# A change to a kernel

A Trainium2 kernel in raw Bass for eight cores. Each change is traced through the code before it is run; then its result is given, and at the end why.

## The inputs

From the reference program:

~~~python
kernel_name = 'mk_seq_preln_d1_jaxref_2048_0d474c'
def setup_inputs(seed: int = 0):
    np.random.seed(seed)
    _w = jnp.asarray
    def _L0_attn_setup():
        import jax, jax.numpy as jnp
        import numpy as np
        HID = 2048
        EXPAND = 2
        INTER = EXPAND * HID
        NH = 64
        HD = 64
        NG = 8
        SS = 128
        CK = 4
        CH = 256
        EPS = 1e-06
        CONV_DIM = INTER + 2 * NG * SS
        PROJ = INTER + CONV_DIM + NH
        B_SZ, SEQ = (2, 2048)
        def segment_sum(x):
            T = x.shape[-1]
            x = jnp.repeat(x[..., None], T, axis=-1)
            x = jnp.where(jnp.tril(jnp.ones((T, T), dtype=bool), k=-1), x, 0.0)
            s = jnp.cumsum(x, axis=-2)
            return jnp.where(jnp.tril(jnp.ones((T, T), dtype=bool), k=0), s, -jnp.inf)
        key = jax.random.key(seed)
        ks = jax.random.split(key, 6)
        sc = 0.02
        return {'input_states': jax.random.normal(ks[0], (B_SZ, SEQ, HID), dtype=jnp.float32), 'in_proj_w': jax.random.normal(ks[1], (HID, PROJ), dtype=jnp.float32) * sc, 'conv_w': jax.random.normal(ks[2], (CK, 1, CONV_DIM), dtype=jnp.float32) * sc, 'conv_b': jnp.zeros((CONV_DIM,), dtype=jnp.float32), 'dt_bias': jnp.ones((NH,), dtype=jnp.float32), 'A_log': jnp.log(jnp.arange(1, NH + 1, dtype=jnp.float32)), 'D': jnp.ones((NH,), dtype=jnp.float32), 'norm_w': jnp.ones((INTER,), dtype=jnp.float32), 'out_proj_w': jax.random.normal(ks[3], (INTER, HID), dtype=jnp.float32) * sc}
    _L0_attn_in = _L0_attn_setup()
    def _L0_ffn_setup():
        import jax, jax.numpy as jnp
        import numpy as np
        D_MODEL = 2048
        D_EXPERT = 8192
        EPS = 1e-08
        def ternary_quant(w):
            scale = jnp.mean(jnp.abs(w)) + EPS
            q = jnp.clip(jnp.round(w / scale), -1.0, 1.0) * scale
            return w + jax.lax.stop_gradient(q - w)
        key = jax.random.key(seed)
        k_x, k_up, k_gate, k_down = jax.random.split(key, 4)
        std_in = 1.0 / np.sqrt(D_MODEL)
        std_exp = 1.0 / np.sqrt(D_EXPERT)
        return {'x': jax.random.normal(k_x, (4, 2048, D_MODEL), dtype=jnp.float32), 'W_up': jax.random.normal(k_up, (D_EXPERT, D_MODEL), dtype=jnp.float32) * std_in, 'W_gate': jax.random.normal(k_gate, (D_EXPERT, D_MODEL), dtype=jnp.float32) * std_in, 'W_down': jax.random.normal(k_down, (D_MODEL, D_EXPERT), dtype=jnp.float32) * std_exp}
    _L0_ffn_in = _L0_ffn_setup()
    _d = {
        "L0_attn_input_states": _L0_attn_in["input_states"],
        "L0_attn_in_proj_w": _L0_attn_in["in_proj_w"],
        "L0_attn_conv_w": _L0_attn_in["conv_w"],
        "L0_attn_conv_b": _L0_attn_in["conv_b"],
        "L0_attn_dt_bias": _L0_attn_in["dt_bias"],
        "L0_attn_A_log": _L0_attn_in["A_log"],
        "L0_attn_D": _L0_attn_in["D"],
        "L0_attn_norm_w": _L0_attn_in["norm_w"],
        "L0_attn_out_proj_w": _L0_attn_in["out_proj_w"],
        "L0_ffn_W_up": _L0_ffn_in["W_up"],
        "L0_ffn_W_gate": _L0_ffn_in["W_gate"],
        "L0_ffn_W_down": _L0_ffn_in["W_down"],
    }
    _x0 = _d["L0_attn_input_states"]
    _d["L0_attn_input_states"] = jax.random.normal(jax.random.fold_in(jax.random.key(seed), 1), (8, 2048, 2048), dtype=_x0.dtype)
    del _x0
    return _d
~~~

## The kernel

This version passes the check below. Parts that the changes do not touch are left out, as marked.

~~~python
import numpy as np
import ml_dtypes
import concourse.bass as bass
import concourse.mybir as mybir
from contextlib import ExitStack
from concourse.bass_utils import run_bass_kernel_spmd
F32 = mybir.dt.float32
BF16 = mybir.dt.bfloat16
AF = mybir.ActivationFunctionType
ALU = mybir.AluOpType
AX = mybir.AxisListType
T = 2048
DM = 2048
INTER = 4096
NH, HDIM, NG, SSZ = 64, 64, 8, 128
CONV_DIM = 6144
PROJ = 10304
# ... lines 18 to 23 left out
def make_consts():
# ... lines 25 to 34 left out
    st = np.zeros((128, 128), np.float32)
# ... lines 36 to 38 left out
class K:
# ... lines 40 to 42 left out
    def sb(self, name, cols, dt, rows=128):
# ... lines 44 to 46 left out
    def vb(self, kb, cols):
        o = int(kb * 512)
        return self.M[:, o:o + cols]
    def vf(self, kb, cols):
        return self.vb(kb, 2 * cols).bitcast(F32)
    def build(self):
        nc = self.nc
        inp = lambda n, s, d=F32: nc.dram_tensor(n, list(s), d, kind="ExternalInput").ap()
        scr = lambda n, s, d: nc.dram_tensor(n, list(s), d, kind="Internal").ap()
        self.x_in = inp("x", (T, DM))
        self.wps = inp("wps", (80, 128, 2048))
        self.wdt_in = inp("wdt", (128, 1024))
# ... lines 59 to 62 left out
        self.M = self.sb("arena", 204 * 512, BF16)
        const_in = [
# ... lines 65 to 74 stand in the diff
        c, src = {}, {}
        for n, w, d, r, kb in const_in:
            if kb is None:
                c[n] = self.sb("c_" + n, w, d, r)[:, :]
            else:
                c[n] = self.vb(kb, w) if d == BF16 else self.vf(kb, w)
            if n not in src:
                src[n] = inp(n, (r, w), d)
            self.consts.append((c[n], src[n]))
        self.c = c
# ... lines 85 to 104 stand in the diff
        self.pt = [self.pb[6].bitcast(BF16), self.pb[7].bitcast(BF16)]
        self.s_phase = self.sem("phase_done")
        self.declare()
        with nc.Block() as blk:
            @blk.tensor
# ... lines 110 to 117 stand in the diff
                self.pe_ffn(e)
            @blk.vector
# ... lines 120 to 127 stand in the diff
                self.dve_ffn(e)
            @blk.scalar
            def _(e):
# ... lines 131 to 138 stand in the diff
                self.act_ffn(e)
            @blk.gpsimd
# ... lines 141 to 147 stand in the diff
                self.pool_ffn(e)
            @blk.sync
# ... lines 150 to 156 stand in the diff
                self.sp_out(e)
                self.sp_ffn(e)
        self.ctx.close()
        return nc
    def join(self, e):
        self.phase += 1
        e.drain().then_inc(self.s_phase, 1)
# ... lines 164 to 169 stand in the diff
        self.s_vl = s("vector_job_landed")
        self.s_vjob = s("vector_job_done")
        self.s_wow = s("wo_written")
        self.s_jd = [s(f"down_job_landed{i}") for i in range(4)]
        self.s_djob = s("down_job_done")
        self.s_red = s("sums_reduced")
# ... lines 176 to 184 stand in the diff
        self.s_lnevA = s("ln1_evicted_scalar")
        self.s_wdt = s("wdt_landed")
        self.s_dtV = s("dt_vector_step")
        self.s_dtA = s("dt_scalar_step")
        self.s_dtP = s("dt_matmul_done")
        self.s_tab = s("decay_tables_written")
# ... lines 191 to 200 left out
        self.s_dmm = s("decay_exponents_done")
        self.s_sm = [s("decay_rows_landed0"), s("decay_rows_landed1")]
# ... lines 203 to 242 left out
        self.s_ow = [s(f"out_written{i}") for i in range(4)]
        self.s_gram = s("y_squares_done")
# ... lines 245 to 322 stand in the diff
        return self.feats()[:, j, :]
    def feats(self):
        return self.vb(112, 9216).rearrange("p (j c) -> p j c", j=6)
    def gates(self):
        return self.vb(130, 6144).rearrange("p (j c) -> p j c", j=4)
# ... lines 328 to 330 left out
    def acc(self, v):
        return self.vf(148.25 + 2.0625 * (v % 2), 514)
    def at(self, kb, q, cols):
        w = cols * 2 / 1024
        return self.vb(kb + w * (q % 2), cols)
# ... lines 336 to 343 left out
    def mov(self, q):
        return self.at(169, q, 1024)
    def stat(self, q):
        return self.at(173, q, 128)
# ... lines 348 to 367 left out
    def hg(self, k, q):
        o = 384 * (q // 16 % 2) + 128 * k + q % 16 * 8
        return self.vf(193, 768)[:, o:o + 8]
# ... lines 371 to 374 left out
    def slabs_of(self, hf):
        return range(5 * hf, 5 * hf + 5)
    def steps_of(self, m, hf):
        return [(i, q) for i, q in enumerate(range(4 * m - 5 + 2 * hf, 4 * m - 3 + 2 * hf))
                if 0 <= q < 128]
    def pos(self, q):
        return q * 128 % 1536
# ... lines 382 to 394 stand in the diff
                     start=True, stop=True).then_inc(self.s_dtP, 1)
        for b in range(2):
# ... lines 397 to 403 stand in the diff
    def dve_dt(self, e):
# ... lines 405 to 410 stand in the diff
                        ).then_inc(self.s_dtV, 1)
        e.wait_ge(self.s_dtA, 3)
        e.scalar_tensor_tensor(self.t2, self.t1, 0.0, self.t2, ALU.max, ALU.add
                               ).then_inc(self.s_dtV, 1)
        e.wait_ge(self.s_dtV, 2)
        e.tensor_tensor(h16(self.t1), h16(self.t2),
# ... lines 417 to 424 stand in the diff
        e.wait_ge(self.s_dtV, 5)
# ... lines 426 to 438 stand in the diff
        e.wait_ge(self.s_dtP, 4)
# ... lines 440 to 447 stand in the diff
                e.wait_ge(self.s_spt, 1)
            else:
                e.wait_ge(self.s_dtA, 3 + k)
            e.dma_start(out=self.tab_s.transpose([2, 1, 0, 3])[k],
                        in_=self.tabs[k].rearrange("p (g c) -> p g c", g=8)).then_inc(self.s_tab, 16)
        for k in (3, 0, 1, 2):
            if k == 3:
                e.wait_ge(self.s_dtA, 7)
# ... lines 456 to 470 stand in the diff
                ahead = dict(self.steps_of(m, hf + 1))
# ... lines 472 to 477 stand in the diff
                        self.pe_x2(e, steps[0])
                    if 2 <= i < 4 and i - 2 in ahead:
# ... lines 480 to 482 left out
    def pe_slab(self, e, m, j):
# ... lines 484 to 491 left out
        for k in range(16):
            mm = e.matmul(self.pb[n % 3], w[:, k * 128:(k + 1) * 128],
                          self.xlnT()[:, k, tb * 512:(tb + 1) * 512],
                          start=(k == 0), stop=(k == 15))
        mm.then_inc(self.s_dn, 1)
    def tr_bank(self):
        return self.pb[3].bitcast(BF16)
    def scores(self):
        return self.pb[3][:, 320:448]
    def pe_x1(self, e, m, q):
# ... lines 502 to 505 left out
        for j in range(5):
            e.transpose(self.tr_bank()[:, j * 128:(j + 1) * 128], self.feat(j)[:, p:p + 128],
                        self.c["ident_b"])
# ... lines 509 to 514 stand in the diff
        for b in range(2):
            e.matmul(self.pb[4 + b].rearrange("p (h l) -> p h l", h=4), self.c["ident_b"],
                     self.c["mask_neg"].unsqueeze(1).broadcast_to([128, 4, 128]),
                     start=True, stop=False)
        for b in range(2):
            mm = e.matmul(self.pb[4 + b], self.stat(q), self.mov(q)[:, b * 512:(b + 1) * 512],
                          start=False, stop=True)
        mm.then_inc(self.s_dmm, 1)
    def pe_x2(self, e, q):
# ... lines 524 to 528 left out
        e.matmul(self.pb[6], self.c["ident_b"],
# ... lines 530 to 533 left out
        for h in range(8):
            y = self.pb[6][:, (h // 2) * 128:(h // 2 + 1) * 128]
            mm = e.matmul(y, self.hsdt(q)[:, h * 128:(h + 1) * 128],
                          self.Mbuf(q)[:, h * 128:(h + 1) * 128], start=False,
                          stop=(c == 0 and h == 7))
            if c:
                mm = e.matmul(y, self.Spad(q)[:, h * 128:(h + 1) * 128],
                              self.Chbuf(q)[:, h * 128:(h + 1) * 128], start=False,
                              stop=(h == 7))
        mm.then_inc(self.s_y, 1)
# ... lines 544 to 546 left out
        e.matmul(self.pb[7], self.btm(q), self.hsdec(q), start=True, stop=True
                 ).then_inc(self.s_x2, 1)
    def dve_fused(self, e):
        for i in range(2):
            e.memset(self.hsdt(i), 0.0)
# ... lines 552 to 557 stand in the diff
                steps = dict(self.steps_of(m, hf))
                v = 6 * m + 3 * hf
# ... lines 560 to 572 left out
                    self.dve_m(e, steps[1])
                if 0 in steps:
# ... lines 575 to 580 stand in the diff
                    self.dve_conv(e, v + 2)
                last = steps.get(1)
# ... lines 583 to 591 left out
    def dve_conv(self, e, v):
# ... lines 593 to 595 left out
        for i, k in enumerate((0, 2, 3)):
            if i:
                e.wait_ge(self.s_cv, 4 * v + i)
            e.scalar_tensor_tensor(a[:, lo:hi], x[:, lo + k:hi + k], self.cw(v, k), a[:, lo:hi],
                                   ALU.mult, ALU.add).then_inc(self.s_cv, 1)
# ... lines 601 to 604 left out
    def dve_tr(self, e, q):
# ... lines 606 to 611 left out
        e.tensor_tensor(self.hsdt_heads(q),
                        self.tr_bank()[:, 0:512].rearrange("p (a x d) -> p a x d", a=4, x=2),
                        self.hg(0, q).rearrange("p (a x) -> p a x", a=4).unsqueeze(3)
                        .broadcast_to([128, 4, 2, 64]), ALU.mult).then_inc(self.s_trd, 1)
    def dve_ch(self, e, q):
# ... lines 617 to 619 left out
        e.tensor_tensor(h8(self.Chbuf(q)), h8(self.eac(q)),
                        self.feat(5)[:, p:p + 128].unsqueeze(1).broadcast_to([128, 8, 128]),
                        ALU.mult).then_inc(self.s_ch, 1)
# ... lines 623 to 629 left out
    def dve_y(self, e, q):
# ... lines 631 to 635 left out
        e.tensor_tensor(self.yf(q).rearrange("p (j l) -> p j l", j=4),
                        self.pb[6].rearrange("p (j l) -> p j l", j=4),
                        self.gates()[:, :, p:p + 128], ALU.mult).then_inc(self.s_yev, 1)
# ... lines 639 to 641 left out
        if c:
            e.wait_ge(self.s_smul, q - q // 16 * 2)
            e.wait_ge(self.s_scast, self.n_upd(q - 1))
            e.tensor_add(self.S32(), self.Stmp(), self.pb[7]).then_inc(self.s_sadd, 1)
        else:
            if q:
                e.wait_ge(self.s_scast, self.n_upd(q - 1))
# ... lines 649 to 690 stand in the diff
        return self.vf((104, 196, 200)[i % 3], 1024)
    def job_out(self, i):
        return self.vb((104, 196, 200)[i % 3], 1024)
    def wo_half(self, dram, w):
        return dram[w // 2 * 128:w // 2 * 128 + 128, w % 2 * 1024:w % 2 * 1024 + 1024]
    def sum_col(self, t, half):
        o = 128 * (t % 2) + t // 2 * 2 + half
        return self.sums[:, o:o + 1]
    def load_job(self, e, i):
        n, k = divmod(i, 3)
        if n >= 64:
            return
        if k == 2 and n:
            e.wait_ge(self.s_wow, 16 * n)
        elif n:
            e.wait_ge(self.s_job, i - 2)
        src = self.wo_half(self.wo, n) if k == 2 else self.wtile(2 * n + k)[:, 0:1024]
        e.dma_start(out=self.job_buf(i), in_=src).then_inc(self.s_jl[k], 16)
    def act_job(self, e, i):
        n, k = divmod(i, 3)
        e.wait_ge(self.s_jl[k], 16 * (n + 1))
        if k < 2:
            e.activation(self.job_out(i), self.job_buf(i), AF.Abs,
                         accum_out=self.sum_col(2 * n + k, 0)).then_inc(self.s_job, 1)
        else:
            e.activation(self.job_out(i), self.job_buf(i), AF.Identity,
                         scale=self.c["nwcol"][:, n // 2:n // 2 + 1]).then_inc(self.s_job, 1)
    def store_wo(self, e, i):
        e.wait_ge(self.s_job, i + 1)
        e.dma_start(out=self.wo_half(self.wo_b, i // 3), in_=self.job_out(i)
                    ).then_inc(self.s_wow, 16)
    def dve_job(self, e, q):
        e.wait_ge(self.s_vl, 16 * (q + 1))
        e.tensor_reduce(self.sum_col(q, 1), self.vf(108, 1024), axis=AX.X, op=ALU.add,
                        apply_absolute_value=True).then_inc(self.s_vjob, 1)
    def load_dve_job(self, e, q):
        if q:
            e.wait_ge(self.s_vjob, q)
        e.dma_start(out=self.vf(108, 1024), in_=self.wtile(q)[:, 1024:2048]).then_inc(self.s_vl, 16)
    def act_evict(self, e, v, n):
# ... lines 731 to 735 left out
        e.activation(self.xc(v)[:, 3:515], self.pb[n % 3], AF.Copy).then_inc(self.s_rel, 1)
        e.wait_ge(self.s_rel, n + 1)
        e.activation(self.acc(v)[:, lo:hi], self.xc(v)[:, lo + 1:hi + 1], AF.Identity,
                     scale=self.cw(v, 1), bias=self.c["convb"][:, s:s + 1]).then_inc(self.s_tap, 1)
# ... lines 740 to 761 left out
    def act_exp(self, e, q):
        e.wait_ge(self.s_dmm, q + 2)
        if q >= 2:
            e.wait_ge(self.s_m, q - 1)
        e.activation(self.Ebuf(q), self.P[:, 2048:3072], AF.Exp).then_inc(self.s_exp, 1)
    def act_state(self, e, q):
# ... lines 768 to 770 left out
        e.activation(self.Spad(q + 1).rearrange("p (a x d) -> p a x d", a=4, x=4)[:, :, 0:4:3, :],
                     self.S32().rearrange("p (a x d) -> p a x d", a=4, x=2), AF.Copy
                     ).then_inc(self.s_scast, 1)
    def load_w(self, e, s):
# ... lines 775 to 786 stand in the diff
                    if i == 0:
                        self.pool_smult(e, q)
# ... lines 789 to 791 left out
                if m % 4 == 3 and m < 32:
                    for j in self.slabs_of(hf):
# ... lines 794 to 797 left out
    def pool_step(self, e, m, q):
# ... lines 799 to 802 left out
        e.tensor_tensor(self.dhs(q).rearrange("p (j l) -> p j l", j=4),
                        self.feats()[:, 0:4, p:p + 128],
                        self.c["dcol"][:, 4 * g:4 * g + 4].unsqueeze(2).broadcast_to([128, 4, 128]),
                        ALU.mult).then_inc(self.s_dh, 1)
        e.wait_ge(self.s_trd, 3 * q + 3)
        self.wait_tables(e, q)
        e.tensor_tensor(self.hsdec(q).rearrange("p (a x d) -> p a x d", a=4, x=2),
                        self.hsdt_heads(q),
                        self.hg(1, q).rearrange("p (a x) -> p a x", a=4).unsqueeze(3)
                        .broadcast_to([128, 4, 2, 64]), ALU.mult).then_inc(self.s_hdec, 1)
    def pool_smult(self, e, q):
# ... lines 814 to 818 left out
        e.tensor_tensor(self.Stmp().rearrange("p (h d) -> p h d", h=8),
                        self.S32().rearrange("p (h d) -> p h d", h=8),
                        self.hg(2, q).unsqueeze(2).broadcast_to([128, 8, 64]),
                        ALU.mult).then_inc(self.s_smul, 1)
    def sp_fused(self, e):
        self.load_tables(e, 0)
        for i in range(2):
# ... lines 826 to 831 stand in the diff
            if q < 127:
                self.load_dve_job(e, q + 1)
# ... lines 834 to 846 left out
    def load_tables(self, e, g):
        e.dma_start(out=self.vf(193, 768)[:, 384 * (g % 2):384 * (g % 2) + 384],
                    in_=self.tab_s[g].rearrange("p k c -> p (k c)")).then_inc(self.s_tg[g % 2], 16)
    def load_decays(self, e, q):
# ... lines 851 to 868 stand in the diff
    def yn_buf(self, tt):
        return self.vb(176 + 8 * (tt % 2), 4096)
    def xr_buf(self, tt):
        return self.vf(160 + 8 * (tt % 2), 2048)
    def xl2(self):
        return self.vb(192, 2048)
    def xT(self):
        return self.vb(128, 16384).rearrange("p (t k c) -> p t k c", t=8, k=16)
# ... lines 877 to 890 left out
        for tt in range(16):
# ... lines 892 to 902 left out
    def pe_out_mm(self, e, u, k):
        tt, db = divmod(u, 4)
        y = self.yn_buf(tt)[:, k * 128:(k + 1) * 128]
        mm = e.matmul(self.pb[u % 5], y, self.wo_slab(k)[:, db * 512:(db + 1) * 512],
                      start=(k == 0), stop=(k == 31))
        if k == 31:
            mm.then_inc(self.s_omm, 1)
        if db == 0:
            mm = e.matmul(self.gram(tt), y, y, start=(k == 0 and tt != 1),
                          stop=(k == 31 and tt != 0))
            if k == 31:
                mm.then_inc(self.s_gram, 1)
# ... lines 915 to 939 left out
    def pe_ln2_transpose(self, e, tt, banks):
        e.wait_ge(self.s_oxl, tt + 1)
        for k in range(16):
            tr = e.transpose(banks[k // 8][:, (k % 8) * 128:(k % 8 + 1) * 128],
                             self.xl2()[:, k * 128:(k + 1) * 128], self.c["ident_b"])
            if k % 8 == 7:
                tr.then_inc(self.s_otr, 1)
    def dve_out(self, e):
        st = self.st2
# ... lines 949 to 951 left out
        for tt in range(16):
# ... lines 953 to 956 left out
            e.scalar_tensor_tensor(self.gram(tt), self.gram(tt), 1.0, self.c["ident_b"], ALU.mult,
                                   ALU.mult, accum_out=st[:, 36:37]).then_inc(self.s_gex, 1)
            e.wait_ge(self.s_xr[tt % 2], 16 * (tt // 2 + 1))
            e.wait_ge(self.s_rms, 2 * tt + 2)
            for db in range(4):
# ... lines 962 to 967 left out
                e.scalar_tensor_tensor(xb[:, db * 512:(db + 1) * 512], self.pb[u % 5],
                                       st[:, 38:39], xb[:, db * 512:(db + 1) * 512],
                                       ALU.mult, ALU.add).then_inc(self.s_oadd, 1)
# ... lines 971 to 974 left out
            e.bn_aggr(st[:, 32:34], st[:, 0:24]).then_inc(self.s_ost, 1)
# ... lines 976 to 978 left out
            e.tensor_scalar(self.xl2(), xb, st[:, 32:33], st[:, 34:35],
                            ALU.subtract, ALU.mult).then_inc(self.s_oxl, 1)
# ... lines 981 to 990 left out
    def act_ln2_evict(self, e, tt, banks):
        e.wait_ge(self.s_otr, 2 * tt + 2)
        self.wait_x2_free(e, tt)
        e.activation(self.x2_dst(tt)[:, 8:16, :], banks[1].rearrange("p (k c) -> p k c", c=128),
                     AF.Copy).then_inc(self.s_oevA, 1)
    def act_scales(self, e, lo, hi, bank):
        c = self.c_scal
        e.wait_ge(self.s_sum, lo // 2 + 1)
        e.activation(c[:, lo:hi], bank[:, 0:hi - lo], AF.Identity, scale=1.0 / (DE * DM),
                     bias=self.c["eps128"][:, 0:1]).then_inc(self.s_scl, 1)
# ... lines 1001 to 1003 left out
        if lo == 0:
            e.activation(c[:, 7:8], c[:, 0:1], AF.Copy, scale=-1.0).then_inc(self.s_scal, 1)
# ... lines 1006 to 1008 left out
    def act_out(self, e):
# ... lines 1010 to 1012 left out
        st = self.st2
        self.act_scales(e, 0, 2, self.pb[6])
        for tt in range(16):
            e.wait_ge(self.s_gex, tt + 1)
            e.activation(st[:, 37:38], st[:, 36:37], AF.Ln, scale=1.0 / INTER,
                         bias=self.c["eps128"][:, 2:3]).then_inc(self.s_rms, 1)
# ... lines 1019 to 1021 left out
            e.activation(st[:, 38:39], st[:, 37:38], AF.Exp, scale=-0.5).then_inc(self.s_rms, 1)
# ... lines 1023 to 1038 left out
            e.activation(st[:, 34:35], st[:, 35:36], AF.Exp, scale=-0.5).then_inc(self.s_rstd, 1)
# ... lines 1040 to 1043 left out
        for tt in range(16):
# ... lines 1045 to 1064 left out
    def wait_used(self, e, u):
        half, n = divmod(u, 96)
        m = n - 64
        if m >= 0 and m % 8 == 7:
            e.wait_ge(self.s_dmm2, 32 * half + (m // 8 + 1) * 8)
        else:
            e.wait_ge(self.s_wused, 92 * half + n + 1 - max(m, 0) // 8)
# ... lines 1072 to 1083 left out
    def quantise(self, e, t):
# ... lines 1085 to 1097 left out
        e.scalar_tensor_tensor(self.ring(t), w, self.c_scal[:, 10 + mi:11 + mi], self.ring(t),
                               ALU.is_lt, ALU.subtract).then_inc(self.s_q, 1)
# ... lines 1100 to 1108 left out
    def wait_tiles(self, e, half, t):
# ... lines 1110 to 1113 left out
    def pe_unit0(self, e):
# ... lines 1115 to 1118 left out
        for blk in range(2):
# ... lines 1120 to 1124 left out
            for part in range(2):
                self.wait_tiles(e, 0, part)
                for k in range(16):
                    mm = e.matmul(self.pb[4 + 2 * part + blk],
# ... lines 1129 to 1131 left out
                if blk and part == 0:
                    mm.then_inc(self.s_umm, 1)
        mm.then_inc(self.s_wused, 1)
    def pe_ffn(self, e):
        for half in range(2):
            for n in range(64):
# ... lines 1138 to 1152 left out
                for part in range(2):
# ... lines 1154 to 1156 left out
                    self.wait_tiles(e, half, t)
                    for k in range(16):
                        for blk in range(2):
                            mm = e.matmul(self.pb[b + 2 * part + blk],
# ... lines 1161 to 1163 left out
                    if part == 0:
                        mm.then_inc(self.s_umm, 1)
                mm.then_inc(self.s_wused, 1)
            for m in range(32):
                db, g8 = divmod(m, 8)
                for i in range(2):
                    self.wait_tiles(e, half, 128 + 2 * m + i)
                for j in range(8):
# ... lines 1172 to 1175 left out
                    elif g8 == 0 and j % 4 == 0:
                        e.wait_ge(self.s_h, 64 * half + 63 + j // 4)
                    for es in range(8):
                        mm = e.matmul(self.pb[tt], self.h(8 * g8 + es)[:, tt * 128:(tt + 1) * 128],
                                      self.ring(2 * m + es // 4)[:, (es % 4) * 512:(es % 4 + 1) * 512],
                                      start=(g8 == 0 and es == 0), stop=(g8 == 7 and es == 7))
                    if g8 == 7:
                        mm.then_inc(self.s_dmm2, 1)
                if g8 < 7:
                    mm.then_inc(self.s_wused, 1)
    def dve_ffn(self, e):
        for half in range(2):
            for n in range(64):
# ... lines 1189 to 1192 left out
                e.wait_ge(self.s_usil, 64 * half + n + 1)
                self.wait_used(e, 96 * half + n)
                e.tensor_mul(self.h(n), self.h(n), self.P[:, (b + 2) * 512:(b + 4) * 512]
                             ).then_inc(self.s_h, 1)
            for m in range(32):
# ... lines 1198 to 1201 left out
                if g8 == 7:
                    for j in range(8):
# ... lines 1204 to 1206 left out
                        e.scalar_tensor_tensor(self.x1_piece(v), self.pb[(j + 4) % 8],
                                               self.c_scal[:, 6:7], self.x1_piece(v),
                                               ALU.mult, ALU.add).then_inc(self.s_dnev, 1)
    def out_piece(self, dram, v):
        half, db, j = v // 32, v // 8 % 4, v % 8
# ... lines 1212 to 1232 left out
    def act_ffn(self, e):
        for half in range(2):
            for n in range(64):
                b = self.up_banks(n)
                e.wait_ge(self.s_umm, 64 * half + n + 1)
                e.activation(self.h(n), self.P[:, b * 512:(b + 2) * 512], AF.Silu,
                             scale=self.c_scal[:, 7:8]).then_inc(self.s_usil, 1)
# ... lines 1240 to 1271 left out
def prep_base(L0_attn_in_proj_w, L0_attn_conv_w, L0_attn_conv_b, L0_attn_dt_bias,
# ... lines 1273 to 1280 left out
    wdt = np.asarray(L0_attn_in_proj_w, np.float32)[:, PROJ - NH:].reshape(16, 128, NH)
# ... lines 1282 to 1307 left out
~~~

## The check

Each version is built for the chip and then run in the instruction-level simulator with its race detector on. The run must end, and the outputs must be finite and agree with the reference within bounds. A version can fail by a data race, a semaphore race, a deadlock, NaN or inf, wrong values, a read of memory that it has not written, or a refusal by the build. The simulator fills memory that was never written with NaN and refuses most reads of bytes that still belong to an earlier tile. The race detector takes semaphore waits and drains, with what follows from them, as order. Queue order serves between TensorE's matmuls and transposes, except in the row-tile case below; on another engine it does not order a compute instruction's write after an earlier compute instruction's read, whatever the distance. It also counts as data races, when nothing orders them, two engines on one PSUM bank and 32-partition quadrant, reads included; two matmuls from different row tiles of one tiling mode into one bank and quadrant; and two Pool instructions in which different Q7 cores both read or both write the same 16 partitions, the cores being counted from each operand's start partition. A wait on an engine's compute instruction covers its earlier compute instructions. Most reads of SBUF or PSUM bytes last written under another tensor's name are refused, padding included.

## Change 1, to the kernel above

~~~diff
--- before.py
+++ after.py
@@ -65,10 +65,10 @@
             ("ident_b", 128, BF16, 128, None), ("eps128", 4, F32, 128, None),
             ("ones_f", 128, F32, 128, None),
             ("convw", NSLAB * 4, F32, 128, None), ("convb", NSLAB, F32, 128, None),
-            ("mask_neg", 128, BF16, 128, None), ("dtb128", NH, F32, 128, 145.25),
+            ("mask_neg", 128, BF16, 128, None), ("dtb128", NH, F32, 128, 174.5),
             ("dcol", 32, F32, 128, None), ("nwcol", 32, F32, 128, None),
-            ("cums_pos", 128, F32, 128, 144), ("rev_strict", 128, F32, 128, 144.5),
-            ("alog128", NH, F32, 128, 145.5),
+            ("cums_pos", 128, F32, 128, 173.5), ("rev_strict", 128, F32, 128, 174),
+            ("alog128", NH, F32, 128, 152.75),
             ("minus_rows", 128, BF16, 128, 173), ("minus_rows", 128, BF16, 128, 173.25),
             ("head_ind", 1024, BF16, 128, 169), ("head_ind", 1024, BF16, 128, 171)]
         self.consts = []
@@ -85,20 +85,20 @@
         self.out = nc.dram_tensor("out", [T, DM], F32, kind="ExternalOutput").ap()
         self.tern_s = scr("tern_s", (192, 128, 2048), BF16)
         self.wo_b = scr("wo_b", (INTER, DM), BF16)
-        self.dec_s = scr("dec_s", (8, 2, 8, 3, 8, 128), BF16)
-        self.eac_s = scr("eac_s", (8, 2, 8, 8, 128), BF16)
+        self.dec_s = scr("dec_s", (8, 2, 3, 64, 128), BF16)
+        self.eac_s = scr("eac_s", (8, 2, 64, 128), BF16)
         self.tab_s = scr("tab_s", (8, 128, 3, 128), F32)
         self.ynT_s = scr("ynT_s", (16, 128, 32, 128), BF16)
         self.x1_s = scr("x1_s", (T, DM), F32)
         self.x2T_s = scr("x2T_s", (128, 8, 16, 128), BF16)
-        self.c_expa = self.vf(145.75, NH)
+        self.c_expa = self.vf(152.5, NH)
         self.sums = self.sb("abs_sums", 256, F32)
         self.c_scal = self.sb("c_scal", 16, F32)
         self.st2 = self.sb("ln_stats", 80, F32)
         self.t1, self.t2 = self.vf(153, 1024), self.vf(157, 1024)
         self.wdt = self.vb(161, 1024)
         self.r1 = self.vf(165, 1024)
-        self.tabs = [self.vf(o, 1024) for o in (196, 200, 161)]
+        self.tabs = [self.vf(o, 1024) for o in (104, 108, 161)]
         self.split = [self.vb(o, 1024) for o in (181, 183, 189, 191)]
         self.P = self.ctx.enter_context(nc.psum_tensor("pb", [128, 4096], F32))
         self.pb = [self.P[:, i * 512:(i + 1) * 512] for i in range(8)]
@@ -110,8 +110,6 @@
             def _(e):
                 self.phase = 0
                 self.pe_ln1(e)
-                self.join(e)
-                self.pe_dt(e)
                 self.pe_fused(e)
                 self.join(e)
                 self.pe_out(e)
@@ -120,8 +118,6 @@
             def _(e):
                 self.phase = 0
                 self.dve_ln1(e)
-                self.join(e)
-                self.dve_dt(e)
                 self.dve_fused(e)
                 self.join(e)
                 self.dve_out(e)
@@ -131,8 +127,6 @@
                 self.phase = 0
                 self.act_consts(e)
                 self.act_ln1(e)
-                self.join(e)
-                self.act_dt(e)
                 self.act_fused(e)
                 self.join(e)
                 self.act_out(e)
@@ -141,7 +135,6 @@
             def _(e):
                 self.phase = 0
                 self.pool_ln1(e)
-                self.join(e)
                 self.pool_fused(e)
                 self.join(e)
                 self.pool_out(e)
@@ -150,7 +143,6 @@
             def _(e):
                 self.phase = 0
                 self.sp_ln1(e)
-                self.join(e)
                 self.sp_dt(e)
                 self.sp_fused(e)
                 self.join(e)
@@ -164,6 +156,7 @@
         e.wait_ge(self.s_phase, 5 * self.phase)
     def declare(self):
         s = self.sem
+        self.s_first = s("first_const_landed")
         self.s_const = s("const_landed")
         self.s_jl = [s(f"job_landed{i}") for i in range(3)]
         self.s_job = s("job_done")
@@ -176,9 +169,10 @@
         self.s_sum = s("sums_broadcast")
         self.s_scl = s("mean_done")
         self.s_scal = s("scales_ready")
-        self.s_x = [s(f"x_landed{i}") for i in range(3)]
+        self.s_x = [s(f"x_landed{i}") for i in range(4)]
         self.s_lnst = s("ln1_stat_step")
         self.s_lnrs = s("ln1_rstd_step")
+        self.s_lnb = s("ln1_bias_done")
         self.s_lnx = s("ln1_normed")
         self.s_lntr = s("ln1_transposed")
         self.s_lnevV = s("ln1_evicted_vector")
@@ -245,78 +239,105 @@
         self.s_gex = s("y_squares_taken")
         self.s_rms = s("rms_step")
     def act_consts(self, e):
-        for dst, src in self.consts:
+        for dst, src in self.consts[:2]:
+            e.dma_start(out=dst, in_=src).then_inc(self.s_first, 16)
+        e.wait_ge(self.s_first, 32)
+    def pool_consts(self, e):
+        for dst, src in self.consts[2:]:
             e.dma_start(out=dst, in_=src).then_inc(self.s_const, 16)
-        e.wait_ge(self.s_const, 16 * len(self.consts))
-        e.activation(self.c_expa[:, :], self.c["alog128"], AF.Exp)
+    def wait_consts(self, e):
+        e.wait_ge(self.s_const, 16 * (len(self.consts) - 2))
     def wtile(self, t):
         if t >= 128:
             return self.wd_in[t - 128]
         return (self.wg_in if t % 2 else self.wu_in)[t // 2]
     def x_buf(self, tt):
-        return self.vf(112 + 8 * (tt % 3), 2048)
+        return self.vf(112 + 8 * (tt % 4), 2048)
     def xl1(self, tt):
-        return self.vb(136 + 4 * (tt % 2), 2048)
+        return self.vb((181, 192)[tt % 2], 2048)
+    def st1(self, tt):
+        return self.vf(189 + 0.25 * (tt % 4), 64)
     def xlnT(self):
         return self.vb(0, 32768).rearrange("p (k c) -> p k c", k=16)
     def ln1_bank(self, tt, half):
-        return self.pb[4 + 2 * (tt % 2) + half].bitcast(BF16)
+        return self.pb[2 * (tt % 2) + half].bitcast(BF16)
     def sp_ln1(self, e):
         for tt in range(16):
-            if tt >= 3:
-                e.wait_ge(self.s_lnx, tt - 2)
+            if tt >= 4:
+                e.wait_ge(self.s_lnx, tt - 3)
             e.dma_start(out=self.x_buf(tt), in_=self.x_in[tt * 128:(tt + 1) * 128, :]
-                        ).then_inc(self.s_x[tt % 3], 16)
+                        ).then_inc(self.s_x[tt % 4], 16)
     def dve_ln1(self, e):
-        for tt in range(17):
+        for tt in range(18):
             if tt < 16:
-                st = self.st2[:, 40 * (tt % 2):40 * (tt % 2) + 40]
+                st = self.st1(tt)
                 xs = self.x_buf(tt)
-                e.wait_ge(self.s_x[tt % 3], 16 * (tt // 3 + 1))
+                e.wait_ge(self.s_x[tt % 4], 16 * (tt // 4 + 1))
                 for b in range(4):
                     e.bn_stats(st[:, 6 * b:6 * b + 6], xs[:, b * 512:(b + 1) * 512]
                                ).then_inc(self.s_lnst, 1)
                 e.wait_ge(self.s_lnst, 5 * tt + 4)
                 e.bn_aggr(st[:, 32:34], st[:, 0:24]).then_inc(self.s_lnst, 1)
-            if tt:
-                self.dve_ln1_evict(e, tt - 1)
-            if tt < 16:
-                e.wait_ge(self.s_lnrs, 2 * tt + 2)
-                if tt >= 2:
-                    e.wait_ge(self.s_lntr, 2 * tt - 2)
-                e.tensor_scalar(self.xl1(tt), xs, st[:, 32:33], st[:, 34:35],
-                                ALU.subtract, ALU.mult).then_inc(self.s_lnx, 1)
+            if 0 < tt < 17:
+                st = self.st1(tt - 1)
+                e.wait_ge(self.s_lnrs, 2 * tt)
+                e.tensor_scalar(st[:, 36:37], st[:, 32:33], st[:, 34:35], -1.0, ALU.mult, ALU.mult
+                                ).then_inc(self.s_lnb, 1)
+            if tt > 1:
+                self.dve_ln1_evict(e, tt - 2)
     def dve_ln1_evict(self, e, tt):
         e.wait_ge(self.s_lntr, 2 * tt + 1)
         e.tensor_copy(self.xlnT()[:, 0:8, tt * 128:(tt + 1) * 128],
                       self.ln1_bank(tt, 0).rearrange("p (k c) -> p k c", c=128)
                       ).then_inc(self.s_lnevV, 1)
     def act_ln1(self, e):
-        for tt in range(17):
+        for tt in range(18):
             if tt < 16:
-                st = self.st2[:, 40 * (tt % 2):40 * (tt % 2) + 40]
+                st = self.st1(tt)
                 e.wait_ge(self.s_lnst, 5 * tt + 5)
                 e.activation(st[:, 35:36], st[:, 33:34], AF.Ln, bias=self.c["eps128"][:, 1:2]
                              ).then_inc(self.s_lnrs, 1)
                 e.wait_ge(self.s_lnrs, 2 * tt + 1)
                 e.activation(st[:, 34:35], st[:, 35:36], AF.Exp, scale=-0.5
                              ).then_inc(self.s_lnrs, 1)
-            if tt:
-                e.wait_ge(self.s_lntr, 2 * tt)
-                e.activation(self.xlnT()[:, 8:16, (tt - 1) * 128:tt * 128],
-                             self.ln1_bank(tt - 1, 1).rearrange("p (k c) -> p k c", c=128), AF.Copy
+            if 0 < tt < 17:
+                st = self.st1(tt - 1)
+                e.wait_ge(self.s_lnb, tt)
+                if tt > 2:
+                    e.wait_ge(self.s_lntr, 2 * tt - 4)
+                e.activation(self.xl1(tt - 1), self.x_buf(tt - 1), AF.Identity, scale=st[:, 34:35],
+                             bias=st[:, 36:37]).then_inc(self.s_lnx, 1)
+            if tt > 1:
+                e.wait_ge(self.s_lntr, 2 * tt - 2)
+                e.activation(self.xlnT()[:, 8:16, (tt - 2) * 128:(tt - 1) * 128],
+                             self.ln1_bank(tt - 2, 1).rearrange("p (k c) -> p k c", c=128), AF.Copy
                              ).then_inc(self.s_lnevA, 1)
     def pe_ln1(self, e):
-        for tt in range(16):
-            e.wait_ge(self.s_lnx, tt + 1)
-            if tt >= 2:
-                e.wait_ge(self.s_lnevV, tt - 1)
-                e.wait_ge(self.s_lnevA, tt - 1)
-            for k in range(16):
-                tr = e.transpose(self.ln1_bank(tt, k // 8)[:, (k % 8) * 128:(k % 8 + 1) * 128],
-                                 self.xl1(tt)[:, k * 128:(k + 1) * 128], self.c["ident_b"])
-                if k % 8 == 7:
-                    tr.then_inc(self.s_lntr, 1)
+        e.wait_ge(self.s_first, 32)
+        for tt in range(17):
+            if tt < 16:
+                e.wait_ge(self.s_lnx, tt + 1)
+                if tt >= 2:
+                    e.wait_ge(self.s_lnevV, tt - 1)
+                    e.wait_ge(self.s_lnevA, tt - 1)
+                for k in range(16):
+                    tr = e.transpose(self.ln1_bank(tt, k // 8)[:, (k % 8) * 128:(k % 8 + 1) * 128],
+                                     self.xl1(tt)[:, k * 128:(k + 1) * 128], self.c["ident_b"])
+                    if k % 8 == 7:
+                        tr.then_inc(self.s_lntr, 1)
+            if tt == 1:
+                e.wait_ge(self.s_wdt, 16)
+            if tt:
+                self.pe_dt_raw(e, tt - 1)
+    def pe_dt_raw(self, e, tt):
+        e.wait_ge(self.s_lnevV, tt + 1)
+        e.wait_ge(self.s_lnevA, tt + 1)
+        for k in range(16):
+            mm = e.matmul(self.pb[6 + tt // 8][:, (tt % 8) * 64:(tt % 8 + 1) * 64],
+                          self.xlnT()[:, k, tt * 128:(tt + 1) * 128],
+                          self.wdt[:, k * 64:(k + 1) * 64], start=(k == 0), stop=(k == 15))
+        if tt == 15:
+            mm.then_inc(self.s_dmm, 1)
     def w_slot(self, s):
         return self.vb(64 + 4 * (s % NW), 2048)
     def feat(self, j):
@@ -382,13 +403,6 @@
     def n_upd(self, q):
         return 15 * (q // 16) + min(q % 16, 14) + 1
     def pe_dt(self, e):
-        e.wait_ge(self.s_wdt, 16)
-        for tt in range(16):
-            for k in range(16):
-                mm = e.matmul(self.pb[6 + tt // 8][:, (tt % 8) * 64:(tt % 8 + 1) * 64],
-                              self.xlnT()[:, k, tt * 128:(tt + 1) * 128],
-                              self.wdt[:, k * 64:(k + 1) * 64], start=(k == 0), stop=(k == 15))
-        mm.then_inc(self.s_dmm, 1)
         e.wait_ge(self.s_dtV, 3)
         for b in range(2):
             e.matmul(self.pb[4 + b], self.c["rev_strict"], self.t1[:, b * 512:(b + 1) * 512],
@@ -397,7 +411,9 @@
             e.matmul(self.pb[6 + b], self.c["ones_f"], self.t1[:, b * 512:(b + 1) * 512],
                      start=True, stop=True).then_inc(self.s_dtP, 1)
         for b in range(8):
-            mm = e.matmul(self.pb[b // 4][:, (b % 4) * 128:(b % 4 + 1) * 128],
+            if b == 4:
+                e.wait_ge(self.s_dtA, 4)
+            mm = e.matmul(self.pb[3 + b // 4][:, (b % 4) * 128:(b % 4 + 1) * 128],
                           self.t1[:, b * 128:(b + 1) * 128], self.c["cums_pos"],
                           start=True, stop=True)
         mm.then_inc(self.s_dtP, 1)
@@ -405,6 +421,7 @@
         sp = self.tabs[0]
         h16 = lambda t: t.rearrange("p (c h) -> p c h", c=16)
         h168 = lambda t: t.rearrange("p (c g h) -> p c g h", c=16, g=8)
+        self.wait_consts(e)
         e.wait_ge(self.s_dmm, 1)
         e.tensor_tensor(h16(self.t1), h16(self.P[:, 3072:4096]),
                         self.c["dtb128"].unsqueeze(1).broadcast_to([128, 16, 64]), ALU.add
@@ -417,8 +434,9 @@
                         self.c_expa[:, :].unsqueeze(1).broadcast_to([128, 16, 64]), ALU.mult
                         ).then_inc(self.s_dtV, 1)
         e.tensor_copy(self.by_group(sp), h168(self.t2)).then_inc(self.s_spt, 1)
+    def dve_dt_split(self, e):
         e.wait_ge(self.s_dtA, 7)
-        e.tensor_tensor(self.r1, self.P[:, 0:1024], self.split[0], ALU.subtract
+        e.tensor_tensor(self.r1, self.P[:, 1536:2560], self.split[0], ALU.subtract
                         ).then_inc(self.s_dtV, 1)
         e.wait_ge(self.s_dtV, 4)
         e.tensor_copy(self.split[1], self.r1).then_inc(self.s_dtV, 1)
@@ -426,13 +444,16 @@
         e.tensor_tensor(self.split[2], self.r1, self.split[1], ALU.subtract
                         ).then_inc(self.s_dtV, 1)
     def act_dt(self, e):
-        h168 = lambda t: t.rearrange("p (c g h) -> p c g h", c=16, g=8)
+        self.wait_consts(e)
+        e.activation(self.c_expa[:, :], self.c["alog128"], AF.Exp)
         e.wait_ge(self.s_dtV, 1)
         e.activation(self.t2, self.t1, AF.Abs).then_inc(self.s_dtA, 1)
         e.wait_ge(self.s_dtA, 1)
         e.activation(self.t2, self.t2, AF.Exp, scale=-1.0).then_inc(self.s_dtA, 1)
         e.wait_ge(self.s_dtA, 2)
         e.activation(self.t2, self.t2, AF.Ln, bias=self.c["eps128"][:, 3:4]).then_inc(self.s_dtA, 1)
+    def act_dt_tables(self, e):
+        h168 = lambda t: t.rearrange("p (c g h) -> p c g h", c=16, g=8)
         e.wait_ge(self.s_dtP, 2)
         e.activation(self.by_group(self.tabs[1]), h168(self.P[:, 2048:3072]), AF.Exp, scale=-1.0
                      ).then_inc(self.s_dtA, 1)
@@ -440,8 +461,8 @@
         e.activation(self.by_group(self.tabs[2]), h168(self.P[:, 3072:4096]), AF.Exp, scale=-1.0
                      ).then_inc(self.s_dtA, 1)
         e.wait_ge(self.s_dtP, 5)
-        e.activation(self.split[3], self.P[:, 0:1024], AF.Exp, scale=-1.0).then_inc(self.s_dtA, 1)
-        e.activation(self.split[0], self.P[:, 0:1024], AF.Copy).then_inc(self.s_dtA, 1)
+        e.activation(self.split[3], self.P[:, 1536:2560], AF.Exp, scale=-1.0).then_inc(self.s_dtA, 1)
+        e.activation(self.split[0], self.P[:, 1536:2560], AF.Copy).then_inc(self.s_dtA, 1)
     def sp_dt(self, e):
         for k in range(3):
             if k == 0:
@@ -456,15 +477,11 @@
             elif k:
                 e.wait_ge(self.s_dtV, 4 + k)
             for cp in range(2):
-                for g in range(8):
-                    r = cp * 64 + g * 8
-                    src = self.split[k][r:r + 8, :].rearrange("h (c l) -> h c l", c=8)
-                    dst = self.eac_s[:, cp, g] if k == 3 else self.dec_s[:, cp, g, k]
-                    e.dma_start(out=dst.transpose([1, 0, 2]), in_=src).then_inc(self.s_tab, 16)
-        e.wait_ge(self.s_tab, 16 * 67)
+                src = self.split[k][cp * 64:cp * 64 + 64, :].rearrange("h (c l) -> h c l", c=8)
+                dst = self.eac_s[:, cp] if k == 3 else self.dec_s[:, cp, k]
+                e.dma_start(out=dst.transpose([1, 0, 2]), in_=src).then_inc(self.s_tab, 16)
+        e.wait_ge(self.s_tab, 16 * 11)
     def pe_fused(self, e):
-        e.wait_ge(self.s_dtA, 7)
-        e.wait_ge(self.s_dtV, 4)
         for m in range(34):
             for hf in range(2):
                 steps = dict(self.steps_of(m, hf))
@@ -472,6 +489,8 @@
                 for i, j in enumerate(self.slabs_of(hf)):
                     if m < 32:
                         self.pe_slab(e, m, j)
+                    if m + hf == 0 and i == 2:
+                        self.pe_dt(e)
                     if i < 2 and i in steps:
                         self.pe_x1(e, m, steps[i])
                     if i == 2 and 0 in steps:
@@ -509,6 +528,9 @@
         e.matmul(self.scores(), self.feat(4)[:, p:p + 128], self.feat(5)[:, p:p + 128],
                  start=True, stop=True).then_inc(self.s_x1, 1)
     def pe_decay(self, e, q):
+        if q == 0:
+            e.wait_ge(self.s_dtA, 7)
+            e.wait_ge(self.s_dtV, 4)
         e.wait_ge(self.s_sm[q % 2], 32 * (q // 2 + 1))
         if q:
             e.wait_ge(self.s_exp, q)
@@ -552,6 +574,7 @@
             e.memset(self.Spad(i), 0.0).then_inc(self.s_clr, 1)
         for v in range(6):
             e.memset(self.xc(v), 0.0).then_inc(self.s_clr, 1)
+        self.dve_dt(e)
         last = None
         for m in range(34):
             for hf in range(2):
@@ -575,6 +598,8 @@
                     self.dve_y(e, steps[0])
                 if m < 32:
                     self.dve_conv(e, v + 1)
+                    if v == 0:
+                        self.dve_dt_split(e)
                 if 1 in steps:
                     self.dve_job(e, steps[1])
                 if m < 32:
@@ -649,42 +674,53 @@
             e.tensor_copy(self.S32(), self.pb[7]).then_inc(self.s_sadd, 1)
     def act_fused(self, e):
         e.wait_ge(self.s_clr, 8)
-        e.wait_ge(self.s_tab, 16 * 67)
-        for i in range(3):
-            self.load_job(e, i)
+        self.act_dt(e)
         last = None
         for m in range(34):
             for hf in range(2):
                 steps, ahead = dict(self.steps_of(m, hf)), dict(self.steps_of(m, hf + 1))
-                v, n, job = 6 * m + 3 * hf, 10 * m + 5 * hf, 3 * (2 * m + hf)
+                v, n, job = 6 * m + 3 * hf, 10 * m + 5 * hf, 3 * (2 * m + hf) - 3
                 if m < 32:
                     self.act_evict(e, v, n)
                 if last is not None:
                     self.act_state(e, last)
                 if m < 32:
-                    self.act_job(e, job)
+                    if job >= 0:
+                        self.act_job(e, job)
                     self.act_gate(e, n + 1)
                     if 0 < job:
                         self.load_job(e, job + 2)
                     self.act_silu(e, v)
                     self.act_evict(e, v + 1, n + 2)
-                    self.load_job(e, job + 3)
+                    if job >= 0:
+                        self.load_job(e, job + 3)
                 if 0 in ahead:
                     self.act_exp(e, ahead[0])
                 if 0 in steps:
                     self.act_state(e, steps[0])
                 if m < 32:
-                    self.act_job(e, job + 1)
+                    if job >= 0:
+                        self.act_job(e, job + 1)
+                    else:
+                        self.act_dt_tables(e)
                     self.act_evict(e, v + 2, n + 3)
                     self.load_job(e, job + 4)
                 if 1 in ahead:
                     self.act_exp(e, ahead[1])
                 if m < 32:
-                    self.act_job(e, job + 2)
+                    if job >= 0:
+                        self.act_job(e, job + 2)
                     self.act_gate(e, n + 4)
-                    self.store_wo(e, job + 2)
+                    if job >= 0:
+                        self.store_wo(e, job + 2)
+                    else:
+                        self.load_job(e, 2)
                     self.act_silu(e, v + 1)
                     self.act_silu(e, v + 2)
+                elif m == 32 and hf == 0:
+                    for i in range(3):
+                        self.act_job(e, job + i)
+                    self.store_wo(e, job + 2)
                 last = steps.get(1)
         e.wait_ge(self.s_wow, 16 * 64)
     def job_buf(self, i):
@@ -775,12 +811,13 @@
         e.dma_start(out=self.w_slot(s), in_=self.wps[s]).then_inc(self.s_wl[s % NW], 16)
     def pool_ln1(self, e):
         e.dma_start(out=self.wdt, in_=self.wdt_in).then_inc(self.s_wdt, 16)
+        self.pool_consts(e)
         for s in range(NW):
             if s in (0, 3):
                 e.wait_ge(self.s_lnx, 8 + 5 * (s // 3))
             self.load_w(e, s)
     def pool_fused(self, e):
-        e.wait_ge(self.s_tab, 16 * 67)
+        e.wait_ge(self.s_tab, 16 * 11)
         for m in range(34):
             for hf in range(2):
                 for i, q in self.steps_of(m, hf):
@@ -826,6 +863,7 @@
             self.load_decays(e, i)
             self.load_eac(e, i)
         self.load_dve_job(e, 0)
+        self.load_job(e, 0)
         for q in range(2, 4):
             self.load_decays(e, q)
         for q in range(128):
@@ -851,18 +889,16 @@
         g, c = divmod(q, 16)
         if q >= 2:
             e.wait_ge(self.s_dmm, q)
-        e.dma_start(out=self.stat(q)[0:24, :],
-                    in_=self.dec_s[c // 2, c % 2, g].rearrange("k h l -> (k h) l")
-                    ).then_inc(self.s_sm[q % 2], 16)
-        e.dma_start(out=self.mov(q)[24:27, :],
-                    in_=self.dec_s[c // 2, c % 2, g].rearrange("k h l -> k (h l)")
+        rows = self.dec_s[c // 2, c % 2][:, 8 * g:8 * g + 8, :]
+        e.dma_start(out=self.stat(q)[0:24, :], in_=rows).then_inc(self.s_sm[q % 2], 16)
+        e.dma_start(out=self.mov(q)[24:27, :], in_=rows.rearrange("k h l -> k (h l)")
                     ).then_inc(self.s_sm[q % 2], 16)
     def load_eac(self, e, q):
         g, c = divmod(q, 16)
         if q >= 2:
             e.wait_ge(self.s_ch, q - 1)
         e.dma_start(out=self.eac(q),
-                    in_=self.eac_s[c // 2, c % 2, g].rearrange("h l -> (h l)").unsqueeze(0)
+                    in_=self.eac_s[c // 2, c % 2, 8 * g:8 * g + 8].rearrange("h l -> (h l)").unsqueeze(0)
                     .broadcast_to([128, 1024])).then_inc(self.s_eac[q % 2], 16)
     def wo_slab(self, k):
         return self.vb(4 * k, 2048)
~~~

### Trace

1. Hunks in order.
 - Constants: dtb128 moves to 174.5, cums_pos to 173.5, rev_strict to 174, alog128 to 152.75.
 - Scratch: `dec_s` and `eac_s` are reshaped, `c_expa` goes to 152.5, `tabs` to 104, 108 and 161.
 - Engine programs: the join after ln1 goes, and the dt phase moves into the fused phase.
 - Semaphores: `s_first`, `s_lnb` and a fourth `s_x` are new.
 - ln1: four x buffers, `xl1` at 181 and 192, statistics at 189, PSUM banks 0 to 3, normalisation on ScalarE, raw dt matmuls interleaved.
 - dt: `pe_dt` runs after slab 2 with cumulative sums in banks 3 and 4; vector and scalar parts are split.
 - DMA count: `s_tab` total goes from 67 to 11.
 - `act_fused`: the job index drops by 3, with a tail at `m == 32`.
 - SP issues `load_job(0)`; Pool loads the remaining constants; `load_decays` and `load_eac` use the new layouts.

2. Are the first constants ready in ln1? ScalarE waits `s_first` 32 after loading `consts[:2]`, ident_b and eps128, and PE waits `s_first` 32 as well. The others are waited for by `wait_consts` in `dve_dt` and `act_dt`. PE uses ones_f and rev_strict only after `s_dtV` 3, which follows the DVE wait. Covered.

3. ln1 rings. At trip tt, ScalarE writes xl1(tt-1) over tile tt-3 after `wait_ge(self.s_lntr, 2 * tt - 4)`, which is both halves of tile tt-3. For tt = 3 that is 2, tile 0. x tile 4 waits `s_lnx` 1. The st1 slot of tile 4 is guarded by `s_x[0]` 32, whose load followed `s_lnx` 1, ScalarE's read of tile 0's scale and bias. PE's tile 2 waits both evictions at 1 before rewriting banks 0 and 1. At the end, `pe_dt_raw(15)` waits both evictions at 16, so slab 0 may write bank 0. No cycle appears: at trip tt+1 DVE needs only `s_lnrs`, ScalarE needs `s_lnb`, and PE's dt_raw(tt-1) follows tile tt's transposes, which depend on neither later trip.

4. Without the join, may DVE memset xc while ScalarE still reads x_buf(15), 136 to 144? DVE's last eviction waits `s_lntr` 31; that transpose waited `s_lnx` 16, ScalarE's read of x_buf(15). The order holds. The placement of hsdt and Spad is left out, so any overlap of theirs with t1 or the moved constants cannot be settled here.

5. PSUM in the moved dt part.
 - Banks 6 and 7 are read by DVE for dtV 1; PE rewrites them after `s_dtV` 3.
 - Banks 4 and 5 are read by ScalarE after dtP 2, and PE's cumulative sums reach bank 4 only after `if b == 4: e.wait_ge(self.s_dtA, 4)`.
 - DVE reads banks 3 and 4 after dtA 7, past ScalarE's last read.
 - `pe_decay(0)` waits dtA 7 and dtV 4 before banks 4 and 5 are reused, and it comes at m = 0, hf = 1, i = 3, before `pe_x1` first uses bank 3.

 The Trainium skill's PSUM page treats two engines on one bank and quadrant as a collision, reads included; each pair here is separated by a semaphore.

6. Can the interleaving itself stall at m = 0? PE does slabs 0 to 2, then `pe_dt`, which needs dtV 3 (before DVE's loop) and dtA 4. ScalarE evicts slabs 0 and 2, gates slab 1, then runs `act_dt_tables`; its silu needs DVE's conv of v = 0. DVE runs conv(1), whose input was evicted before the tables, then `dve_dt_split` waits dtA 7. Nothing waits backwards on the printed lines.

7. DRAM tables. SP starts 3 table copies plus 4 × 2 row copies, 11, and waits 16 × 11; Pool waits the same. Source `split[k]` rows 64 by (8, 128) transpose to (c, h, l), and the target `dec_s[:, cp, k]` is (8, 64, 128) transposed [1,0,2] into h, c, l; both become 64, 8, 128. `rows` for the load is (3, 8, 128), giving 24 rows of 128 and 3 of 1024. Both agree.

8. Jobs over 104, 196, 200. `tabs[0]` at 104 is copied out before SP's `load_job(0)`, because `sp_dt` ends with the `s_tab` wait. `tabs[1]` at 108 is likewise free before `load_dve_job(0)`. Closed by `e.wait_ge(self.s_tab, 16 * 11)`.

9. Does every job get a load? Now `job = 3 * (2 * m + hf) - 3`.
 - m = 0, hf = 0: job = -3. `load_job(job + 4)` is 1, and the else branch does `load_job(e, 2)`. SP loads 0.
 - m = 0, hf = 1: job = 0. Loads 3 and 4; `if 0 < job` is false, as 2 is loaded already.
 - m = 1, hf = 0: job = 3. Load 5 comes from `load_job(job + 2)`, then 6 and 7.
 - m = 31, hf = 1: job = 3 × 63 - 3 = 186. Loads are 188, 189 and 190.
 - m = 32, hf = 0: job = 189. The `m < 32` blocks are all skipped, including `self.load_job(e, job + 2)`. The branch does only `self.act_job(e, job + i)` for 189, 190, 191 and `store_wo(191)`.

 So where is load 191 issued? In the older indexing job reached 189 inside `m < 32`, and `load_job(191)` came from there. With the shift, the last such call gives 188.

10. Following that up: `act_job(191)` has n = 63, k = 2 and executes `e.wait_ge(self.s_jl[2], 16 * 64)`, 1024. Increments of `s_jl[2]` come from i = 2 and from job + 2 for job = 3, 6, ..., 186, that is 1 + 62 = 63 loads, 1008. Could another printed call supply it? `job + 3` and `job + 4` have k = 0 and k = 1, and SP's added call is only job 0. Some `sp_fused` and Pool lines are left out, but they are unchanged, and the older code already issued 191 from ScalarE. ScalarE therefore waits for ever, never reaches its join, and every other engine stops at `wait_ge(self.s_phase, ...)`.

11. Remaining places: the final `e.wait_ge(self.s_wow, 16 * 64)` would also lack one store, since wo half 63 is never written. `sum_col` jobs 189 and 190 have their loads, so only the k = 2 job is lost.

12. Weighing: the missing load of job 191 stalls ScalarE on every schedule near the end of the fused phase. A race with the hidden placements of hsdt or Spad is possible but not shown by any printed line. The forecast is a hang on `s_jl[2]`, stuck at 1008 of 1024.

Verdict before the run: it deadlocks (chance of passing: 3 in 100).

### Result

The version deadlocked.

~~~text
DeadlockException: Deadlock detected!
simulate(): machine quiescent with 5 timeline(s) still parked — deadlock:
  Core 0: ACT is stuck at I-36909 (EventSemaphore, just before kernel.py:752): job_landed2 (Sem105) is 1008 and must be >= 1024. Everything found on this core that adds to it has run; ACT I-36854 (DMACopy, kernel.py:744) is the last in program order.
  Core 0: PE is stuck at I-10993 (EventSemaphore, just before kernel.py:558): state_cast (Sem173) is 117 and must be >= 118. ACT I-36914 (Activation, kernel.py:807) would add 1, but comes 5 instructions after I-36909, where ACT is stuck; 2 more instructions would add to it.
  Core 0: PL is stuck at I-39468 (EventSemaphore, just before kernel.py:856): state_added (Sem172) is 118 and must be >= 119. DVE I-31087 (TensorTensor, kernel.py:670) would add 1, but comes 7 instructions after I-31080, where DVE is stuck; 1 more instruction would add to it.
  Core 0: SP is stuck at I-41124 (EventSemaphore, just before kernel.py:873): y_gated (Sem167) is 125 and must be >= 126. DVE I-31083 (TensorTensor, kernel.py:661) would add 1, but comes 3 instructions after I-31080, where DVE is stuck; 2 more instructions would add to it.
  Core 0: DVE is stuck at I-31080 (EventSemaphore, just before kernel.py:661): y_done (Sem166) is 125 and must be >= 126. PE I-11009 (Matmult, kernel.py:562) would add 1, but comes 16 instructions after I-10993, where PE is stuck; 2 more instructions would add to it.
~~~

## Trying a fix

Steps 9 and 10 found this fault: `job_landed2 (Sem105) is 1008 and must be >= 1024` is their `s_jl[2]`, with 63 of 64 loads. The added `m == 32` branch must issue load 191 before `act_job(191)`; ScalarE's earlier jobs and stores already order it there.

~~~diff
--- before.py
+++ after.py
@@ -719,4 +719,5 @@
                     self.act_silu(e, v + 2)
                 elif m == 32 and hf == 0:
+                    self.load_job(e, job + 2)
                     for i in range(3):
                         self.act_job(e, job + i)
~~~

Load 191 waits `s_wow` 16 × 63, which the stores of jobs 2 to 188 supply, so it cannot stall and slot 200 is free. `s_jl[2]` then reaches 1024 and the last store brings `s_wow` to 1024. The four other parked engines follow from ScalarE. What remains is a fault that the deadlock hid: an overlap of moved buffers with left-out placements, or one in the phases after the join. Chance of passing: 82 in 100.

The patched version passed the check.

The run confirms the cause and the forecast: the check now passes, so no fault hid behind the stall. The patched version was not run on a chip. The patch cures the fault, since weight half 63 is now loaded, scaled and stored. It adds no order beyond the wait that `load_job` already carries for buffer reuse, gives up no part of the change, and the printed code shows no other job without its load.

## Why change 1 failed

The rule comes from the code: each `act_job` needs a `load_job` of the same index, issued earlier on ScalarE or by another engine that does not wait for that job, because nothing else adds to `s_jl[k]`. Before the change, `job` reached 189 at m = 31, hf = 1, still inside `if m < 32`, so the guarded `self.load_job(e, job + 2)` supplied job 191 in the same trip that used it.

A chip would likely hang too, since the wait is a real semaphore wait with no remaining increment (not run).

The trace in hindsight. The verdict was right, and steps 9 and 10 decided it.

Step 10 is false in "every other engine stops at `wait_ge(self.s_phase, ...)`": PE, Pool, SP and DVE park earlier, on `state_cast`, `state_added`, `y_gated` and `y_done`.

Step 3 is false in "DVE needs only `s_lnrs`": trip tt+1 also waits `s_x`, `s_lnst` and, through `dve_ln1_evict`, `s_lntr` at 2tt - 1. It is also false that tile tt's transposes "depend on neither later trip": they wait `s_lnx` tt + 1, which ScalarE adds in trip tt+1. The absence of a stall there still holds.

Step 7 is false in "transpose to (c, h, l)": the source is only split, by `"h (c l) -> h c l"`, and stays in the order h, c, l; only the target is transposed. Its conclusion that both become 64, 8, 128 holds.

Step 4 left the placement of hsdt and Spad open; the patched version's pass settles that for this check. Steps 4 to 6 leaned partly on left-out lines.

To carry over. When a software pipeline's job index is shifted and its last jobs move to a tail outside the loop guard, count the loads issued per landing semaphore against the last job's wait, including loads that the guarded body issued ahead.
